# Layer norm, first-25-neighbour max aggregation, projection, ReLU and residual add

A Trainium2 kernel in raw Bass, and a series of changes to it. Each change is traced through the code, then its result is given.

The kernel takes the 8 × 1024 adjacency rows in 16 groups of 512, with a loop of four groups that is run ITERS - 1 times and then emitted once more with fixed numbers. For each group the tensor engine transposes the mask and forms prefix counts and ranks in PSUM, the scalar engine evacuates them, and the vector engine turns ranks into one-hot selectors. One-hot matmuls against a high and a low fp16 part of the normalised features pick neighbours into `picked`, and the vector engine keeps running maxima in `best`. Ranks above BASE are handled by late rounds, whose number is counted on the chip and loaded into registers by the tensor and vector engines. Every hand-over between the five engines is a counting semaphore with a hand-computed threshold, and GPSIMD does the centring, scaling and low fp16 part once per batch.

## The reference

~~~python
import numpy as np
import jax
import jax.numpy as jnp
def _softmax(x, axis=-1):
    return jax.nn.softmax(x, axis=axis)
def _gelu(x):
    return jax.nn.gelu(x, approximate=True)
def _silu(x):
    return jax.nn.silu(x)
def _sigmoid(x):
    return jax.nn.sigmoid(x)
def _layernorm(x, axis=-1, eps=1e-05):
    m = jnp.mean(x, axis=axis, keepdims=True)
    v = jnp.var(x, axis=axis, keepdims=True)
    return (x - m) / jnp.sqrt(v + eps)
def _scatter_add(tgt, idx, src, axis=0):
    return tgt.at[idx].add(src)
def _segment_sum(src, seg, n):
    return jax.ops.segment_sum(src, seg, n)
kernel_name = 'mk_adj_preln_d1_adj_r2_c5be2c'
def setup_inputs(seed: int=0):
    np.random.seed(seed)
    _w = jnp.asarray
    def _rec_inputs():
        import jax
        import jax.numpy as jnp
        _gk = jax.random.key(seed)
        x = -0.0005146 + 1 * jax.random.normal(jax.random.fold_in(_gk, 1), (8, 1024, 128), jnp.float32)
        _w = (1.0 + jnp.arange(1024, dtype=jnp.float32)) ** (-0.5)
        _w = _w / _w.mean()
        _pij = jnp.clip(0.015625 * _w[:, None] * _w[None, :], 0.0, 1.0)
        _a = jax.random.uniform(jax.random.fold_in(_gk, 2), (8, 1024, 1024)) < _pij
        adj = _a.astype(jnp.int32)
        return (x, adj)
    x, adj = _rec_inputs()
    def _L0_gnn_setup():
        import jax, jax.numpy as jnp
        import numpy as np
        B, N, C, OUT, S = (4, 1024, 128, 128, 25)
        DENSITY = 0.008
        key = jax.random.key(seed)
        kA, kX, kW = jax.random.split(key, 3)
        A = jax.random.bernoulli(kA, DENSITY, (B, N, N)).astype(jnp.int32)
        X = jax.random.normal(kX, (B, N, C), dtype=jnp.float32)
        W = jax.random.normal(kW, (2 * C, OUT), dtype=jnp.float32) * np.float32(1.0 / np.sqrt(2 * C))
        b = jnp.zeros((OUT,), dtype=jnp.float32)
        return {'A': A, 'X': X, 'W': W, 'b': b}
    _L0_gnn_all = _L0_gnn_setup()
    _L0_gnn_in = {k: v for k, v in _L0_gnn_all.items() if k in ('W', 'b')}
    del _L0_gnn_all
    return {'x': x, 'adj': adj, 'L0_gnn_W': _L0_gnn_in['W'], 'L0_gnn_b': _L0_gnn_in['b']}
def reference(x, adj, L0_gnn_W, L0_gnn_b):
    import jax
    import jax.numpy as jnp
    def _L0_gnn_ref(A, X, W, b):
        import jax, jax.numpy as jnp
        import numpy as np
        B, N, C, OUT, S = (4, 1024, 128, 128, 25)
        DENSITY = 0.008
        mask = A != 0
        neg_inf = jnp.float32(-jnp.inf)
        pri = -jnp.arange(N, dtype=jnp.float32)
        scores = jnp.where(mask, pri, neg_inf)
        vals, idx = jax.lax.top_k(scores, S)
        valid = vals > neg_inf
        feats = jax.vmap(lambda x, i: x[i])(X, idx)
        feats = jnp.where(valid[..., None], feats, neg_inf)
        agg = feats.max(axis=2)
        degree = mask.sum(axis=-1)
        agg = jnp.where((degree <= S)[..., None], jnp.maximum(agg, 0.0), agg)
        h = jnp.concatenate([X, agg], axis=-1)
        out = jax.nn.relu(jnp.einsum('bnf,fo->bno', h, W) + b)
        return out
    h = jnp.maximum(_layernorm(x, axis=-1), 0.0)
    x = x + _L0_gnn_ref(adj, h, L0_gnn_W, L0_gnn_b)
    return x
_drawn_inputs = setup_inputs
def setup_inputs(seed=0):
    import zlib
    import numpy as np
    out = dict(_drawn_inputs(seed))
    spreads = {'L0_gnn_b': (0.0, 0.1)}
    factors = {}
    for name, (base, spread) in spreads.items():
        noise = np.random.default_rng([zlib.crc32(name.encode()), seed]).standard_normal(out[name].shape)
        drawn = base * np.exp(spread * noise) if base else spread * noise
        out[name] = jnp.asarray(drawn.astype(out[name].dtype))
    for name, factor in factors.items():
        out[name] = (out[name] * factor).astype(out[name].dtype)
    return out
~~~

## The kernel

This version passes the check below.

~~~python
from contextlib import ExitStack
import concourse.bass as bass
from concourse import mybir
F32 = mybir.dt.float32
F16 = mybir.dt.float16
BF16 = mybir.dt.bfloat16
I32 = mybir.dt.int32
ALU = mybir.AluOpType
ACT = mybir.ActivationFunctionType
AX = mybir.AxisListType
P = 128
NEIGHBOURS = 25
BASE = 4
EPS = 1e-5
SCALE = 4096.0
BIG = 128.0
def build(nc, x, adj, W, b, out):
    B, N, C = x.shape
    K = N // P
    ROWS = 512
    Q = ROWS // P
    GROUPS = B * N // ROWS
    PER_BATCH = N // ROWS
    UNROLL = 2 * PER_BATCH
    ITERS = GROUPS // UNROLL
    PAIRS = K // 2
    HALF = K // 2
    PART = P // 4
    USES = BASE * PAIRS
    READ = USES - 2
    def spread_over(first, last):
        return [[k for k in range(K) if use == first + k * (last - first + 1) // K] for use in range(USES)]
    LATE_WITH, PREFIX_WITH, RANK_WITH = spread_over(5, 8), spread_over(5, 12), spread_over(9, 13)
    LATE_HOT_USES, COUNT_USE, MASK_USES = (10, 11), 9, (4, 9)
    STATS_USES, MOMENTS_USE, SPREAD_USE, GAIN_USE = (4, 5), 6, 7, 8
    CHAINS, LINK = 4, 2
    SKEWS = 16 * (2 * CHAINS - 1)
    TURNS = K // 2
    FIRST_RING = 2 * TURNS + K
    RING = 2 * K + TURNS
    LATE_AT, RANK_AT, TURN_AT = 0, K, 2 * K
    assert C == P and K == 8 and PER_BATCH == 2 and BASE == 4
    assert RING % 2 == 0 and FIRST_RING % 2 == 0
    adj_v = adj.rearrange("b (h p q) j -> (b h) p (q j)", p=P, q=Q)
    xres_v = x.rearrange("b (h p q) c -> (b h) p (q c)", p=P, q=Q)
    out_v = out.rearrange("b (h p q) c -> (b h) p (q c)", p=P, q=Q)
    x_v = x.rearrange("b (p k) c -> b p (k c)", k=K)
    with ExitStack() as ctx:
        def sb(name, shape, dt):
            return ctx.enter_context(nc.sbuf_tensor(name, shape, dt))
        def psum(name, shape, dt):
            return ctx.enter_context(nc.psum_tensor(name, shape, dt))
        def sem(name):
            return ctx.enter_context(nc.semaphore(name))
        ones = sb("ones", [P, P], BF16)
        eye = sb("eye", [P, P], BF16)
        eye32 = sb("eye32", [P, P], F32)
        upto = sb("upto", [P, P], BF16)
        before = sb("before", [P, P], BF16)
        rank_w = sb("rank_w", [P, P], BF16)
        minus_w = sb("minus_w", [P, P], BF16)
        numbers = sb("numbers", [P, 32], F32)
        numbers_i = sb("numbers_i", [P, 32], I32)
        half_w = sb("half_w", [P, P], BF16)
        half_ones = sb("half_ones", [P, P], BF16)
        late_bias = sb("late_bias", [P, K], F32)
        late_bias_i = sb("late_bias_i", [P, K], I32)
        bias_late = sb("bias_late", [P, 1], F32)
        bias_cut = sb("bias_cut", [P, 1], F32)
        bias_big = sb("bias_big", [P, 1], F32)
        bias_eps = sb("bias_eps", [P, 1], F32)
        bias_in = sb("bias_in", [3, C], F32)
        bias_part = sb("bias_part", [3, 3, C], BF16)
        bias_rest = sb("bias_rest", [3, 2, C], F32)
        bias_sum = sb("bias_sum", [3, 3, C], BF16)
        bias_parts = sb("bias_parts", [3, Q * C], BF16)
        w_in = sb("w_in", [P, 2, C], F32)
        w_scaled = sb("w_scaled", [P, 2, C], F32)
        adj_in = sb("adj_in", [P, 2, Q * N], I32)
        mask = sb("mask", [P, Q, N], BF16)
        mask_t = sb("mask_t", [P, K, ROWS], BF16)
        past = sb("past", [P, K, ROWS], BF16)
        rank = sb("rank", [P, 2, K, ROWS], BF16)
        late = sb("late", [P, K, ROWS], BF16)
        late_skew = sb("late_skew", [P, K, ROWS], BF16)
        late_rank = sb("late_rank", [P, K, ROWS], BF16)
        late_most = sb("late_most", [P, 1], F32)
        late_other = sb("late_other", [1, CHAINS], F32)
        late_rounds = sb("late_rounds", [P, 2], I32)
        hot = sb("hot", [P, 3, K, ROWS], F16)
        late_hot = sb("late_hot", [P, K, ROWS], F16)
        x_in = sb("x_in", [P, K, C], F32)
        stats = sb("stats", [P, K, 6], F32)
        moments = sb("moments", [P, K, 2], F32)
        held = sb("held", [P, 4], F32)
        spread = sb("spread", [P, K], F32)
        gain = sb("gain", [P, K], F32)
        h32 = sb("h32", [P, K, C], F32)
        h_hi = sb("h_hi", [P, 2, K, C], F16)
        h_lo = sb("h_lo", [P, 2, K, C], F16)
        hi_skew = sb("hi_skew", [P, 2, K, C], F16)
        lo_skew = sb("lo_skew", [P, 2, K, C], F16)
        h_t = sb("h_t", [P, 2, PER_BATCH, Q, P], F32)
        best = sb("best", [P, 2, 2, 2, ROWS], F32)
        agg_t = sb("agg_t", [P, ROWS], F32)
        xres = sb("xres", [P, 2, Q * C], F32)
        picked = [psum(f"picked{s}", [P, 2, ROWS], F32) for s in range(2)]
        ring = [psum(f"ring{s}", [P, ROWS], F32) for s in range(2)]
        ring16 = [r[:, :].bitcast(BF16).rearrange("p (k r) -> p k r", k=2) for r in ring]
        side = psum("side", [P, ROWS], F32)
        final = psum("final", [P, ROWS], F32)
        adj_loaded = [sem(f"adj_loaded{s}") for s in range(2)]
        xres_loaded = [sem(f"xres_loaded{s}") for s in range(2)]
        stored = [sem(f"stored{s}") for s in range(2)]
        x_loaded = sem("x_loaded")
        weights_loaded = sem("weights_loaded")
        bias_step = sem("bias_step")
        basics_made = sem("basics_made")
        consts_made = sem("consts_made")
        mask_made = sem("mask_made")
        ring_written = sem("ring_written")
        prefix_written = sem("prefix_written")
        past_made = sem("past_made")
        ring_read = sem("ring_read")
        late_made = sem("late_made")
        late_skewed = sem("late_skewed")
        h_skewed = sem("h_skewed")
        count_written = sem("count_written")
        late_reduced = sem("late_reduced")
        rounds_known = sem("rounds_known")
        hot_made = sem("hot_made")
        picked_written = sem("picked_written")
        picked_copied = sem("picked_copied")
        picked_read = sem("picked_read")
        late_hot_made = [sem(f"late_hot_made{s}") for s in range(2)]
        late_written = [sem(f"late_written{s}") for s in range(2)]
        late_read = [sem(f"late_read{s}") for s in range(2)]
        fold_step = sem("fold_step")
        agg_made = sem("agg_made")
        final_written = sem("final_written")
        result_made = sem("result_made")
        stats_made = sem("stats_made")
        moments_made = sem("moments_made")
        spread_made = sem("spread_made")
        gain_made = sem("gain_made")
        centred = sem("centred")
        normed_made = sem("normed_made")
        h_made = sem("h_made")
        lo_made = sem("lo_made")
        h_written = sem("h_written")
        h_turned = sem("h_turned")
        block = ctx.enter_context(nc.Block())
        def over_groups(eng, step):
            with eng.Fori(0, ITERS - 1) as it:
                for u in range(UNROLL):
                    step(it, u)
            for u in range(UNROLL):
                step(ITERS - 1, u)
        def g_of(it, u):
            return it * UNROLL + u
        def batch_of(it, u):
            return it * (UNROLL // PER_BATCH) + u // PER_BATCH
        def at_end(it, u, ahead):
            return isinstance(it, int) and it * UNROLL + u + ahead >= GROUPS
        def ring_of(it, u):
            skipped = TURNS if at_end(it, u, 1) else 0
            return (it * UNROLL + u) * RING + FIRST_RING - skipped
        @block.sync
        def _(sp):
            def load_adj(g, slot):
                sp.dma_start(adj_in[:, slot, :], adj_v[g]).then_inc(adj_loaded[slot], 16)
            def load_xres(g, slot):
                sp.dma_start(xres[:, slot, :], xres_v[g]).then_inc(xres_loaded[slot], 16)
            def load_x(batch):
                sp.dma_start(x_in[:, :, :].rearrange("p k c -> p (k c)"), x_v[batch]).then_inc(x_loaded, 16)
            def skew(dst, src, signal):
                for r in range(CHAINS):
                    turn = LINK * r
                    sp.dma_start(dst[r::CHAINS, turn:K, :], src[r::CHAINS, 0:K - turn, :]).then_inc(signal, 16)
                    if r:
                        sp.dma_start(dst[r::CHAINS, 0:turn, :], src[r::CHAINS, K - turn:K, :]).then_inc(signal, 16)
            def skew_late(g):
                sp.wait_ge(late_made, PAIRS * (g + 1))
                skew(late_skew, late, late_skewed)
            def skew_h(batch, slot):
                sp.wait_ge(h_made, 2 * batch + 2)
                skew(hi_skew[:, slot], h_hi[:, slot], h_skewed)
                sp.wait_ge(lo_made, batch + 1)
                skew(lo_skew[:, slot], h_lo[:, slot], h_skewed)
            load_adj(0, 0)
            load_x(0)
            load_adj(1, 1)
            sp.dma_start(w_in[:, :, :], W.rearrange("(s p) n -> p s n", p=P)).then_inc(weights_loaded, 16)
            for i in range(3):
                sp.dma_start(bias_in[i:i + 1, :], b.rearrange("(a n) -> a n", a=1)).then_inc(weights_loaded, 16)
            load_xres(0, 0)
            for g in (0, 1):
                sp.wait_ge(mask_made, Q * (g + 1))
                load_adj(g + 2, g)
            skew_h(0, 0)
            skew_late(0)
            def step(it, u):
                g = g_of(it, u)
                if not at_end(it, u, 1):
                    sp.wait_ge(result_made, g + 1)
                    load_xres(g + 1, (u + 1) % 2)
                if u % PER_BATCH == 0 and not at_end(it, u, PER_BATCH):
                    sp.wait_ge(normed_made, batch_of(it, u) + 1)
                    load_x(batch_of(it, u) + 1)
                if not at_end(it, u, 1):
                    skew_late(g + 1)
                    if u % PER_BATCH == PER_BATCH - 1:
                        skew_h(batch_of(it, u + 1), ((u + 1) // PER_BATCH) % 2)
                sp.wait_ge(result_made, g + 2)
                sp.dma_start(out_v[g], xres[:, u % 2, :]).then_inc(stored[u % 2], 16)
                sp.wait_ge(stored[u % 2], 16 * (it * (UNROLL // 2) + u // 2 + 1))
                if not at_end(it, u, 4):
                    load_adj(g + 4, u % 2)
            over_groups(sp, step)
        @block.gpsimd
        def _(pool):
            nc.gpsimd.memset(ones[:, :], 1.0).then_inc(basics_made, 1)
            nc.gpsimd.memset(eye32[:, :], 1.0).then_inc(basics_made, 1)
            nc.gpsimd.iota(numbers_i[:, :], pattern=[[1, 32]], base=0, channel_multiplier=0).then_inc(basics_made, 1)
            nc.gpsimd.iota(late_bias_i[:, :], pattern=[[0, CHAINS], [P, LINK]], base=1, channel_multiplier=1).then_inc(basics_made, 1)
            nc.gpsimd.memset(half_ones[:, :], 0.5).then_inc(basics_made, 1)
            nc.gpsimd.memset(bias_cut[:, :], -float(NEIGHBOURS)).then_inc(basics_made, 1)
            nc.gpsimd.memset(bias_big[:, :], -BIG).then_inc(basics_made, 1)
            nc.gpsimd.memset(bias_eps[:, :], EPS).then_inc(basics_made, 1)
            nc.gpsimd.memset(bias_late[:, :], -(BASE + 0.5)).then_inc(basics_made, 1)
            pool.wait_ge(basics_made, 9)
            line = dict(pattern=[[1, P]], channel_multiplier=-1, fill=0.0)
            nc.gpsimd.affine_select(out=eye[:, :], in_=ones[:, :], compare_op=ALU.is_equal, base=0, **line).then_inc(basics_made, 1)
            nc.gpsimd.affine_select(out=upto[:, :], in_=ones[:, :], compare_op=ALU.is_ge, base=0, **line).then_inc(basics_made, 1)
            nc.gpsimd.affine_select(out=before[:, :], in_=ones[:, :], compare_op=ALU.is_gt, base=0, **line).then_inc(basics_made, 1)
            nc.gpsimd.affine_select(out=eye32[:, :], in_=eye32[:, :], compare_op=ALU.is_equal, base=0, **line).then_inc(basics_made, 1)
            def low_part(batch, slot):
                pool.wait_ge(h_made, 2 * batch + 2)
                nc.gpsimd.tensor_tensor(h_lo[:, slot, :, :], h32[:, :, :], h_hi[:, slot, :, :], ALU.subtract).then_inc(lo_made, 1)
            def normalize(batch):
                pool.wait_ge(gain_made, 2 * batch + 2)
                mean = moments[:, :, 0:1].to_broadcast([P, K, C])
                nc.gpsimd.tensor_tensor(h32[:, :, :], x_in[:, :, :], mean, ALU.subtract).then_inc(centred, 1)
                pool.wait_ge(centred, batch + 1)
                scale = gain[:, :].unsqueeze(2).to_broadcast([P, K, C])
                nc.gpsimd.tensor_tensor(h32[:, :, :], h32[:, :, :], scale, ALU.mult).then_inc(normed_made, 1)
            normalize(0)
            low_part(0, 0)
            def step(it, u):
                g = g_of(it, u)
                if not at_end(it, u, 1):
                    if u % PER_BATCH == PER_BATCH - 1:
                        normalize(batch_of(it, u + 1))
                        low_part(batch_of(it, u + 1), ((u + 1) // PER_BATCH) % 2)
            over_groups(pool, step)
        @block.scalar
        def _(act):
            act.wait_ge(basics_made, 10)
            def turned_mask(at, n):
                act.wait_ge(ring_written, at + n + 1)
                nc.scalar.activation(mask_t[:, 2 * n:2 * n + 2, :], ring16[n % 2], ACT.Abs).then_inc(ring_read, 1)
            def make_mask(q, slot, loaded, turned):
                act.wait_ge(adj_loaded[slot], loaded)
                act.wait_ge(ring_written, turned)
                nc.scalar.activation(mask[:, q, :], adj_in[:, slot, q * N:(q + 1) * N], ACT.Sign).then_inc(mask_made, 1)
            def stage(at, k, dst, bias):
                act.wait_ge(ring_written, at + k + 1)
                nc.scalar.activation(dst[:, k, :], ring[k % 2][:, :], ACT.Relu, bias=bias).then_inc(ring_read, 1)
            def find_past(g, k):
                act.wait_ge(prefix_written, g * K + k + 1)
                nc.scalar.activation(past[:, k, :], side[:, :], ACT.Relu, bias=bias_cut[:, 0:1]).then_inc(past_made, 1)
            def find_late(p, s, ranked):
                act.wait_ge(ring_read, ranked)
                nc.scalar.activation(late[:, 2 * p:2 * p + 2, :], rank[:, s, 2 * p:2 * p + 2, :], ACT.Sign,
                                     bias=bias_late[:, 0:1]).then_inc(late_made, 1)
            def spreads(batch):
                act.wait_ge(moments_made, K * batch + K)
                nc.scalar.activation(spread[:, :], moments[:, :, 1], ACT.Sqrt, bias=bias_eps[:, 0:1]).then_inc(spread_made, 1)
            def relu_parts(batch, slot):
                act.wait_ge(normed_made, batch + 1)
                nc.scalar.activation(h_hi[:, slot, :, :], h32[:, :, :], ACT.Relu).then_inc(h_made, 1)
                act.wait_ge(h_made, 2 * batch + 1)
                nc.scalar.activation(h32[:, :, :], h32[:, :, :], ACT.Relu).then_inc(h_made, 1)
            def turned_h(batch, slot):
                dst = h_t[:, slot, :, :, :].rearrange("c h q (a n) -> c n q h a", n=2)
                for n, bank in enumerate((side, final)):
                    act.wait_ge(h_written, 2 * batch + n + 1)
                    nc.scalar.copy(dst[:, n, :, :, :],
                                   bank[:, :].rearrange("c (q h a) -> c q h a", q=Q, h=PER_BATCH)).then_inc(h_turned, 1)
            def first_maxima(g, s, half):
                act.wait_ge(picked_written, g * USES + s + 1)
                nc.scalar.copy(best[:, half, s, :, :], picked[s][:, :, :]).then_inc(picked_copied, 1)
            for n in range(TURNS):
                turned_mask(0, n)
            spreads(0)
            relu_parts(0, 0)
            for k in range(K):
                find_past(0, k)
                if k:
                    stage(TURNS, k - 1, rank[:, 0], bias_big[:, 0:1])
            stage(TURNS, K - 1, rank[:, 0], bias_big[:, 0:1])
            turned_h(0, 0)
            find_late(0, 0, FIRST_RING - TURNS)
            act.wait_ge(consts_made, 5)
            for s in range(2):
                first_maxima(0, s, 0)
            for p in range(1, PAIRS):
                find_late(p, 0, FIRST_RING - TURNS)
            for n in range(TURNS):
                turned_mask(FIRST_RING - TURNS, n)
            def step(it, u):
                g = g_of(it, u)
                at = ring_of(it, u)
                more = not at_end(it, u, 1)
                new_batch = more and u % PER_BATCH == PER_BATCH - 1
                batch, slot = batch_of(it, u + 1), ((u + 1) // PER_BATCH) % 2
                for use in range(PAIRS, USES):
                    if use in MASK_USES and not at_end(it, u, 2):
                        make_mask(MASK_USES.index(use), u % 2, 16 * (it * (UNROLL // 2) + u // 2 + 2), at)
                    for k in LATE_WITH[use]:
                        stage(at + LATE_AT, k, late_rank, late_bias[:, k:k + 1])
                    for k in PREFIX_WITH[use] if more else []:
                        find_past(g + 1, k)
                    for k in RANK_WITH[use] if more else []:
                        stage(at + RANK_AT, k, rank[:, (u + 1) % 2], bias_big[:, 0:1])
                    if use == SPREAD_USE and new_batch:
                        spreads(batch)
                if new_batch:
                    relu_parts(batch, slot)
                if more:
                    for p in range(PAIRS):
                        find_late(p, (u + 1) % 2, at + RANK_AT + 2 * p + 2)
                if new_batch:
                    turned_h(batch, slot)
                if not at_end(it, u, 2):
                    for q in range(len(MASK_USES), Q):
                        make_mask(q, u % 2, 16 * (it * (UNROLL // 2) + u // 2 + 2), at)
                if more:
                    for s in range(2):
                        first_maxima(g + 1, s, (u + 1) % 2)
                if not at_end(it, u, 2):
                    for n in range(TURNS):
                        turned_mask(at + TURN_AT, n)
            over_groups(act, step)
        @block.tensor
        def _(pe):
            def take(at):
                if not isinstance(at, int) or at >= 2:
                    pe.wait_ge(ring_read, at - 1)
            def turn_mask(g, at, n):
                if n == 0:
                    pe.wait_ge(mask_made, Q * (g + 1))
                take(at + n)
                for j in range(2):
                    for q in range(Q):
                        last = nc.tensor.transpose(ring16[n % 2][:, j, q * P:(q + 1) * P], mask[:, q, 2 * n + j::K], eye[:, :])
                last.then_inc(ring_written, 1)
            def accumulate(at, k, terms):
                take(at + k)
                for i, (w, m) in enumerate(terms):
                    last = nc.tensor.matmul(ring[k % 2][:, :], w[:, :], m, start=(i == 0), stop=(i == len(terms) - 1))
                last.then_inc(ring_written, 1)
            def lower_sums(turned):
                for k in range(K):
                    if k % 2 == 0:
                        pe.wait_ge(ring_read, turned + k // 2 + 1)
                    nc.tensor.matmul(side[:, :], before[:, :], mask_t[:, k, :], start=(k == 0), stop=(k == K - 1))
            def prefix_sums(g, k):
                if k:
                    pe.wait_ge(past_made, g * K + k)
                nc.tensor.matmul(side[:, :], eye[:, :], mask_t[:, k, :], start=False, stop=True,
                                 skip_group_check=True).then_inc(prefix_written, 1)
            def ranks(g, at, k):
                pe.wait_ge(past_made, g * K + k + 1)
                accumulate(at, k, [(rank_w, mask_t[:, k, :]), (minus_w, past[:, k, :])])
            def late_ranks(g, at, k):
                if k == 0:
                    pe.wait_ge(late_skewed, SKEWS * (g + 1))
                terms = [(half_w, late_skew[:, k, :])]
                if k % LINK:
                    terms.append((half_ones, late_skew[:, k - 1, :]))
                accumulate(at, k, terms)
            def count(g):
                pe.wait_ge(result_made, g + 1)
                for i in range(LINK):
                    for c in range(CHAINS):
                        last = nc.tensor.matmul(final[c * PART:(c + 1) * PART, :], half_ones[:, 0:PART], late_skew[:, LINK * c + i, :],
                                                start=(i == 0), stop=(i == LINK - 1))
                last.then_inc(count_written, 1)
            def turn_h(batch, first):
                pe.wait_ge(h_made, 2 * batch + 2)
                for n, bank in enumerate((side, final)):
                    if n == 1 and not first:
                        pe.wait_ge(rounds_known, 2 * batch)
                    for j in range(4):
                        last = nc.tensor.transpose(bank[:, j * P:(j + 1) * P], h32[:, 4 * n + j, :], eye32[:, :])
                    last.then_inc(h_written, 1)
            def pick(dst, hi, lo, k, onehot, slot, start, stop):
                nc.tensor.matmul(dst, hi[:, slot, k, :], onehot, start=start, stop=False)
                return nc.tensor.matmul(dst, lo[:, slot, k, :], onehot, start=False, stop=stop)
            def pick_pair(g, use, slot):
                t, p = use // PAIRS, use % PAIRS
                if p == 0:
                    pe.wait_ge(hot_made, g * BASE + t + 1)
                if use in (2, 3):
                    pe.wait_ge(picked_copied, g * 2 + use - 1)
                if use > 3:
                    pe.wait_ge(picked_read, g * READ + use - 3)
                for j in range(2):
                    last = pick(picked[p % 2][:, j, :], h_hi, h_lo, 2 * p + j, hot[:, t % 3, 2 * p + j, :], slot, True, True)
                last.then_inc(picked_written, 1)
            def project(g, it, u, new_batch):
                slot = (u // PER_BATCH) % 2
                pe.wait_ge(result_made, g + 1)
                if u % PER_BATCH == 0:
                    pe.wait_ge(h_turned, 2 * batch_of(it, u) + 2)
                if new_batch:
                    pe.wait_ge(h_turned, 2 * batch_of(it, u + 1) + 2)
                part = u % PER_BATCH
                nc.tensor.matmul(final[:, :], ones[0:3, :], bias_parts[:, :], start=True, stop=False)
                for q in range(Q):
                    nc.tensor.matmul(final[:, q * C:(q + 1) * C], h_t[:, slot, part, q, :], w_scaled[:, 0, :],
                                     start=False, stop=False)
                pe.wait_ge(agg_made, g + 1)
                for q in range(Q):
                    last = nc.tensor.matmul(final[:, q * C:(q + 1) * C], agg_t[:, q * P:(q + 1) * P], w_scaled[:, 1, :],
                                            start=False, stop=(q == Q - 1))
                last.then_inc(final_written, 1)
            rounds_done = pe.alloc_register("pe_rounds_done")
            pe.reg_mov(rounds_done, 0)
            pe.wait_ge(basics_made, 10)
            for n in range(TURNS):
                turn_mask(0, 0, n)
            pe.wait_ge(basics_made, 13)
            lower_sums(0)
            pe.wait_ge(consts_made, 5)
            for k in range(K):
                prefix_sums(0, k)
                if k:
                    ranks(0, TURNS, k - 1)
            ranks(0, TURNS, K - 1)
            turn_h(0, True)
            pe.wait_ge(lo_made, 1)
            for use in range(PAIRS):
                pick_pair(0, use, 0)
            for n in range(TURNS):
                turn_mask(1, FIRST_RING - TURNS, n)
            pe.wait_ge(h_turned, 2)
            pe.wait_ge(consts_made, 10)
            def step(it, u):
                g = g_of(it, u)
                at = ring_of(it, u)
                more = not at_end(it, u, 1)
                slot = (u // PER_BATCH) % 2
                next_slot = ((u + 1) // PER_BATCH) % 2
                new_batch = more and u % PER_BATCH == PER_BATCH - 1
                done = pe.snap(rounds_done)
                for use in range(PAIRS, USES):
                    if use == USES - 1 and u % PER_BATCH == 0:
                        pe.wait_ge(h_skewed, 2 * SKEWS * (batch_of(it, u) + 1))
                    pick_pair(g, use, slot)
                    if use == PAIRS and more:
                        lower_sums(at - TURNS)
                    for k in LATE_WITH[use]:
                        late_ranks(g, at + LATE_AT, k)
                    if K - 1 in LATE_WITH[use]:
                        count(g)
                    for k in PREFIX_WITH[use] if more else []:
                        prefix_sums(g + 1, k)
                    for k in RANK_WITH[use] if more else []:
                        ranks(g + 1, at + RANK_AT, k)
                if new_batch:
                    turn_h(batch_of(it, u + 1), False)
                pe.wait_ge(rounds_known, 1)
                pe.wait_ge(rounds_known, g + 1)
                n = pe.value_load(late_rounds[0:1, u % 2:u % 2 + 1], min_val=1, max_val=NEIGHBOURS)
                with pe.Fori(0, n) as r:
                    for s in range(2):
                        pe.wait_ge(picked_read, (g + 1) * READ - 1 + s)
                        pe.wait_ge(late_hot_made[s], done + (r + (g + 1)))
                        pe.wait_ge(late_read[s], done + r + 1)
                        for j in range(2):
                            for i in range(LINK):
                                k = s * HALF + j * LINK + i
                                last = pick(picked[s][:, j, :], hi_skew, lo_skew, k, late_hot[:, k, :], slot, i == 0, i == LINK - 1)
                        last.then_inc(late_written[s], 1)
                pe.reg_add(rounds_done, rounds_done, n)
                if more:
                    done = pe.snap(rounds_done)
                    if new_batch:
                        pe.wait_ge(lo_made, batch_of(it, u + 1) + 1)
                    for use in (0, 1):
                        pe.wait_ge(late_read[use], done + 1)
                        pick_pair(g + 1, use, next_slot)
                if not at_end(it, u, 2):
                    turn_mask(g + 2, at + TURN_AT, 0)
                if more:
                    pick_pair(g + 1, 2, next_slot)
                if not at_end(it, u, 2):
                    turn_mask(g + 2, at + TURN_AT, 1)
                if more:
                    pick_pair(g + 1, 3, next_slot)
                if not at_end(it, u, 2):
                    turn_mask(g + 2, at + TURN_AT, 2)
                    turn_mask(g + 2, at + TURN_AT, 3)
                project(g, it, u, new_batch)
            over_groups(pe, step)
        @block.vector
        def _(dve):
            def make_mask(q, slot, loaded, turned):
                dve.wait_ge(adj_loaded[slot], loaded)
                if turned is not None:
                    dve.wait_ge(ring_written, turned)
                nc.vector.tensor_scalar(mask[:, q, :], adj_in[:, slot, q * N:(q + 1) * N], 0.0, None,
                                        ALU.not_equal).then_inc(mask_made, 1)
            def stats_of(batch, classes):
                dve.wait_ge(x_loaded, 16 * batch + 16)
                for k in classes:
                    nc.vector.bn_stats(stats[:, k, :], x_in[:, k, :]).then_inc(stats_made, 1)
            def moments_of(batch):
                dve.wait_ge(stats_made, K * (batch + 1))
                nc.vector.memset(held[:, 3:4], 0.0)
                for k in range(K):
                    nc.vector.bn_aggr(moments[:, k, :], stats[:, k, :]).then_inc(moments_made, 1)
            def make_gain(batch):
                dve.wait_ge(spread_made, batch + 1)
                nc.vector.reciprocal(gain[:, :], spread[:, :]).then_inc(gain_made, 1)
                dve.wait_ge(gain_made, 2 * batch + 1)
                nc.vector.tensor_scalar(gain[:, :], gain[:, :], SCALE, None, ALU.mult).then_inc(gain_made, 1)
            def make_hot(t, s):
                nc.vector.tensor_scalar(hot[:, (t - 1) % 3, :, :], rank[:, s, :, :], float(t), None,
                                        ALU.is_equal).then_inc(hot_made, 1)
            def count_rounds(g, s):
                dve.wait_ge(count_written, g + 1)
                nc.vector.tensor_reduce(late_most[:, :], final[:, :], AX.X, ALU.max).then_inc(late_reduced, 1)
                dve.wait_ge(late_reduced, (CHAINS + 1) * g + 1)
                for c in range(CHAINS):
                    nc.vector.tensor_scalar(late_other[:, c:c + 1], late_most[c * PART:c * PART + 1, :], LINK * P / 2, 1.0, ALU.add,
                                            ALU.max).then_inc(late_reduced, 1)
                dve.wait_ge(late_reduced, (CHAINS + 1) * (g + 1))
                nc.vector.tensor_reduce(late_rounds[0:1, s:s + 1], late_other[:, :], AX.X, ALU.max).then_inc(rounds_known, 1)
            def take_pair(g, use, half):
                s = use % 2
                if use < PAIRS:
                    dve.wait_ge(picked_copied, 2 * g + s + 1)
                dve.wait_ge(picked_written, g * USES + use + 1)
                nc.vector.tensor_tensor(best[:, half, s, :, :], picked[s][:, :, :], best[:, half, s, :, :],
                                        ALU.max).then_inc(picked_read, 1)
            def make_late_hot(i, which):
                part = slice(i * HALF, (i + 1) * HALF)
                nc.vector.tensor_scalar(late_hot[:, part, :], late_rank[:, part, :], which, None,
                                        ALU.is_equal).then_inc(late_hot_made[i], 1)
            def finish_group(g, s, loaded):
                dve.wait_ge(final_written, g + 1)
                dve.wait_ge(xres_loaded[s], loaded)
                nc.vector.scalar_tensor_tensor(out=xres[:, s, :], in0=final[:, :], scalar=0.0, in1=xres[:, s, :],
                                               op0=ALU.max, op1=ALU.add).then_inc(result_made, 1)
            rounds_done = dve.alloc_register("dve_rounds_done")
            dve.reg_mov(rounds_done, 0)
            for i, opened in enumerate((result_made, late_read[0], late_read[1])):
                nc.vector.memset(held[:, i:i + 1], 0.0).then_inc(opened, 1)
            for q in range(Q):
                make_mask(q, 0, 16, None)
            stats_of(0, range(K))
            moments_of(0)
            dve.wait_ge(basics_made, 13)
            nc.vector.tensor_copy(numbers[:, :], numbers_i[:, :]).then_inc(consts_made, 1)
            nc.vector.scalar_tensor_tensor(out=rank_w[:, :], in0=eye[:, :], scalar=BIG, in1=upto[:, :], op0=ALU.mult,
                                           op1=ALU.add).then_inc(consts_made, 1)
            nc.vector.tensor_scalar(late_bias[:, :], late_bias_i[:, :], 0.5, -BIG / 2, ALU.mult, ALU.add).then_inc(consts_made, 1)
            dve.wait_ge(consts_made, 2)
            nc.vector.tensor_scalar(half_w[:, :], rank_w[:, :], 0.5, None, ALU.mult).then_inc(consts_made, 1)
            nc.vector.tensor_scalar(minus_w[:, :], eye[:, :], -BIG, None, ALU.mult).then_inc(consts_made, 1)
            make_gain(0)
            for q in range(Q):
                make_mask(q, 1, 16, TURNS)
            dve.wait_ge(ring_read, FIRST_RING - TURNS)
            make_hot(1, 0)
            make_hot(2, 0)
            dve.wait_ge(weights_loaded, 64)
            nc.vector.tensor_scalar(w_scaled[:, :, :], w_in[:, :, :], 1.0 / SCALE, None, ALU.mult).then_inc(consts_made, 1)
            rest = bias_in
            for i in range(3):
                nc.vector.tensor_copy(bias_part[:, i, :], rest[:, :]).then_inc(bias_step, 1)
                dve.wait_ge(bias_step, 2 * i + 1)
                if i < 2:
                    nc.vector.tensor_tensor(bias_rest[:, i, :], rest[:, :], bias_part[:, i, :], ALU.subtract).then_inc(bias_step, 1)
                    rest = bias_rest[:, i, :]
                    dve.wait_ge(bias_step, 2 * i + 2)
            nc.vector.tensor_scalar(bias_sum[:, 0, :], bias_part[:, 0, :], eye32[0:3, 0:1], None, ALU.mult).then_inc(bias_step, 1)
            for i in (1, 2):
                dve.wait_ge(bias_step, 5 + i)
                nc.vector.scalar_tensor_tensor(out=bias_sum[:, i, :], in0=bias_part[:, i, :], scalar=eye32[0:3, i:i + 1],
                                               in1=bias_sum[:, i - 1, :], op0=ALU.mult, op1=ALU.add).then_inc(bias_step, 1)
            dve.wait_ge(bias_step, 8)
            for q in range(Q):
                nc.vector.tensor_copy(bias_parts[:, q * C:(q + 1) * C], bias_sum[:, 2, :]).then_inc(consts_made, 1)
            take_pair(0, 2, 0)
            make_hot(3, 0)
            take_pair(0, 3, 0)
            def step(it, u):
                g, s = g_of(it, u), u % 2
                at = ring_of(it, u)
                more = not at_end(it, u, 1)
                new_batch = more and u % PER_BATCH == PER_BATCH - 1
                batch = batch_of(it, u + 1)
                for use in range(PAIRS, USES):
                    t, p = use // PAIRS, use % PAIRS
                    take_pair(g, use, s)
                    if use == 5:
                        make_hot(BASE, s)
                    if use == COUNT_USE:
                        count_rounds(g, s)
                    if use in LATE_HOT_USES:
                        dve.wait_ge(ring_read, at + RANK_AT)
                        make_late_hot(LATE_HOT_USES.index(use), numbers[:, 1:2])
                    if use in STATS_USES and new_batch:
                        half = STATS_USES.index(use)
                        stats_of(batch, range(half * HALF, (half + 1) * HALF))
                    if use == MOMENTS_USE and new_batch:
                        moments_of(batch)
                    if use == GAIN_USE and new_batch:
                        make_gain(batch)
                if more:
                    dve.wait_ge(ring_read, at + TURN_AT)
                    make_hot(1, 1 - s)
                done = dve.snap(rounds_done)
                dve.wait_ge(rounds_known, 1)
                dve.wait_ge(rounds_known, g + 1)
                n = dve.value_load(late_rounds[0:1, s:s + 1], min_val=1, max_val=NEIGHBOURS)
                with dve.Fori(0, n) as r:
                    for i in range(2):
                        dve.wait_ge(late_written[i], done + r + 1)
                        nc.vector.tensor_tensor(best[:, s, i, :, :], picked[i][:, :, :], best[:, s, i, :, :],
                                                ALU.max).then_inc(late_read[i], 1)
                        make_late_hot(i, numbers[:, bass.ds(r + 2, 1)])
                dve.reg_add(rounds_done, rounds_done, n)
                done = dve.snap(rounds_done)
                for i in range(2):
                    dve.wait_ge(late_read[i], done + 1)
                nc.vector.tensor_tensor(best[:, s, 0, :, :], best[:, s, 0, :, :], best[:, s, 1, :, :], ALU.max).then_inc(fold_step, 1)
                dve.wait_ge(fold_step, g + 1)
                nc.vector.tensor_tensor(agg_t[:, :], best[:, s, 0, 0, :], best[:, s, 0, 1, :], ALU.max).then_inc(agg_made, 1)
                if more:
                    make_hot(2, 1 - s)
                    take_pair(g + 1, 2, 1 - s)
                    make_hot(3, 1 - s)
                if more:
                    take_pair(g + 1, 3, 1 - s)
                finish_group(g, s, 16 * (it * (UNROLL // 2) + u // 2 + 1))
            over_groups(dve, step)
_INS = ["x", "adj", "L0_gnn_W", "L0_gnn_b"]
def kernel(**inputs):
    import numpy as _np
    import concourse.bacc as _bacc
    from concourse import mybir as _mybir
    from concourse.bass_utils import run_bass_kernel_spmd as _run
    nc = _bacc.Bacc("TRN2", target_bir_lowering=False, num_devices=1)
    arrays, args = {}, []
    for name in _INS:
        a = _np.ascontiguousarray(inputs[name])
        arrays[f"in_{name}_dram"] = a
        args.append(nc.dram_tensor(f"in_{name}_dram", a.shape, _mybir.dt.from_np(a.dtype), kind="ExternalInput").ap())
    shape = inputs["x"].shape
    args.append(nc.dram_tensor("out_0_dram", shape, _mybir.dt.float32, kind="ExternalOutput").ap())
    build(nc, *args)
    r = _run(nc, [arrays], core_ids=[0])
    return r.results[0]["out_0_dram"]
~~~

## The check

Each version is built for the chip and then run in the instruction-level simulator with its race detector on. The run must end, and the outputs must be finite and agree with the reference within bounds. A version can fail by a data race (a PSUM bank conflict among them), a semaphore race, a deadlock, NaN or inf, wrong values, a read of memory that it has not written, or a refusal by the build. The simulator fills memory that was never written with NaN and refuses most reads of bytes that still belong to an earlier tile.

## Change 1, to the kernel above

This one passes the check and is taken as given; some later changes start from it.

~~~diff
--- before.py
+++ after.py
@@ -426,6 +426,16 @@
                     last = nc.tensor.matmul(final[:, q * C:(q + 1) * C], agg_t[:, q * P:(q + 1) * P], w_scaled[:, 1, :],
                                             start=False, stop=(q == Q - 1))
                 last.then_inc(final_written, 1)
+            def late_round(g, done, r, slot):
+                for s in range(2):
+                    pe.wait_ge(picked_read, (g + 1) * READ - 1 + s)
+                    pe.wait_ge(late_hot_made[s], done + r + 1)
+                    pe.wait_ge(late_read[s], done + r + 1)
+                    for j in range(2):
+                        for i in range(LINK):
+                            k = s * HALF + j * LINK + i
+                            last = pick(picked[s][:, j, :], hi_skew, lo_skew, k, late_hot[:, k, :], slot, i == 0, i == LINK - 1)
+                    last.then_inc(late_written[s], 1)
             rounds_done = pe.alloc_register("pe_rounds_done")
             pe.reg_mov(rounds_done, 0)
             pe.wait_ge(basics_made, 10)
~~~

## Change 2, on top of change 1

~~~diff
--- before.py
+++ after.py
@@ -86,6 +86,7 @@
         late_rank = sb("late_rank", [P, K, ROWS], BF16)
         late_most = sb("late_most", [P, 1], F32)
         late_other = sb("late_other", [1, CHAINS], F32)
+        late_half = sb("late_half", [1, 1], F32)
         late_rounds = sb("late_rounds", [P, 2], I32)
         hot = sb("hot", [P, 3, K, ROWS], F16)
         late_hot = sb("late_hot", [P, K, ROWS], F16)
@@ -127,6 +128,8 @@
         h_skewed = sem("h_skewed")
         count_written = sem("count_written")
         late_reduced = sem("late_reduced")
+        late_folded = sem("late_folded")
+        late_halved = sem("late_halved")
         rounds_known = sem("rounds_known")
         hot_made = sem("hot_made")
         picked_written = sem("picked_written")
@@ -246,8 +249,28 @@
                 nc.gpsimd.tensor_tensor(h32[:, :, :], h32[:, :, :], scale, ALU.mult).then_inc(normed_made, 1)
             normalize(0)
             low_part(0, 0)
+            most_due = pool.alloc_register("pool_most_due")
+            others_due = pool.alloc_register("pool_others_due")
+            pool.reg_mov(most_due, 0)
+            pool.reg_mov(others_due, 0)
+            def fold_count(s):
+                pool.reg_add(most_due, most_due, 1)
+                pool.reg_add(others_due, others_due, CHAINS)
+                pool.wait_ge(late_reduced, 1)
+                pool.wait_ge(late_reduced, most_due)
+                for c in range(CHAINS):
+                    nc.gpsimd.tensor_scalar(late_other[:, c:c + 1], late_most[c * PART:c * PART + 1, :], LINK * P / 2 - 1, 1.0, ALU.add,
+                                            ALU.max).then_inc(late_folded, 1)
+                pool.wait_ge(late_folded, CHAINS)
+                pool.wait_ge(late_folded, others_due)
+                nc.gpsimd.tensor_scalar(late_half[:, :], late_other[:, 0:1], late_other[:, 1:2], late_other[:, 2:3], ALU.max,
+                                        ALU.max).then_inc(late_halved, 1)
+                pool.wait_ge(late_halved, 1)
+                pool.wait_ge(late_halved, most_due)
+                nc.gpsimd.tensor_scalar(late_rounds[0:1, s:s + 1], late_half[:, :], late_other[:, 3:4], None, ALU.max).then_inc(rounds_known, 1)
             def step(it, u):
                 g = g_of(it, u)
+                fold_count(u % 2)
                 if not at_end(it, u, 1):
                     if u % PER_BATCH == PER_BATCH - 1:
                         normalize(batch_of(it, u + 1))
@@ -540,15 +563,9 @@
             def make_hot(t, s):
                 nc.vector.tensor_scalar(hot[:, (t - 1) % 3, :, :], rank[:, s, :, :], float(t), None,
                                         ALU.is_equal).then_inc(hot_made, 1)
-            def count_rounds(g, s):
+            def count_rounds(g):
                 dve.wait_ge(count_written, g + 1)
                 nc.vector.tensor_reduce(late_most[:, :], final[:, :], AX.X, ALU.max).then_inc(late_reduced, 1)
-                dve.wait_ge(late_reduced, (CHAINS + 1) * g + 1)
-                for c in range(CHAINS):
-                    nc.vector.tensor_scalar(late_other[:, c:c + 1], late_most[c * PART:c * PART + 1, :], LINK * P / 2, 1.0, ALU.add,
-                                            ALU.max).then_inc(late_reduced, 1)
-                dve.wait_ge(late_reduced, (CHAINS + 1) * (g + 1))
-                nc.vector.tensor_reduce(late_rounds[0:1, s:s + 1], late_other[:, :], AX.X, ALU.max).then_inc(rounds_known, 1)
             def take_pair(g, use, half):
                 s = use % 2
                 if use < PAIRS:
@@ -556,6 +573,10 @@
                 dve.wait_ge(picked_written, g * USES + use + 1)
                 nc.vector.tensor_tensor(best[:, half, s, :, :], picked[s][:, :, :], best[:, half, s, :, :],
                                         ALU.max).then_inc(picked_read, 1)
+            def take_late(s, i, done, r):
+                dve.wait_ge(late_written[i], done + r + 1)
+                nc.vector.tensor_tensor(best[:, s, i, :, :], picked[i][:, :, :], best[:, s, i, :, :],
+                                        ALU.max).then_inc(late_read[i], 1)
             def make_late_hot(i, which):
                 part = slice(i * HALF, (i + 1) * HALF)
                 nc.vector.tensor_scalar(late_hot[:, part, :], late_rank[:, part, :], which, None,
@@ -620,7 +641,7 @@
                     if use == 5:
                         make_hot(BASE, s)
                     if use == COUNT_USE:
-                        count_rounds(g, s)
+                        count_rounds(g)
                     if use in LATE_HOT_USES:
                         dve.wait_ge(ring_read, at + RANK_AT)
                         make_late_hot(LATE_HOT_USES.index(use), numbers[:, 1:2])
@@ -640,11 +661,13 @@
                 n = dve.value_load(late_rounds[0:1, s:s + 1], min_val=1, max_val=NEIGHBOURS)
                 with dve.Fori(0, n) as r:
                     for i in range(2):
-                        dve.wait_ge(late_written[i], done + r + 1)
-                        nc.vector.tensor_tensor(best[:, s, i, :, :], picked[i][:, :, :], best[:, s, i, :, :],
-                                                ALU.max).then_inc(late_read[i], 1)
+                        take_late(s, i, done, r)
                         make_late_hot(i, numbers[:, bass.ds(r + 2, 1)])
                 dve.reg_add(rounds_done, rounds_done, n)
+                done = dve.snap(rounds_done)
+                for i in range(2):
+                    take_late(s, i, done, 0)
+                dve.reg_add(rounds_done, rounds_done, 1)
                 done = dve.snap(rounds_done)
                 for i in range(2):
                     dve.wait_ge(late_read[i], done + 1)
~~~

The change moves the fold of `late_most` into a GPSIMD `fold_count` that subtracts one from the count, and adds a `take_late` pass after the vector engine's late loop. Two things are to be checked: whether `late_written` receives an increment for every `take_late` that waits on it, and whether `fold_count` can finish each group before any wait on `rounds_known` depends on it.

`late_written[s]` is raised only inside the tensor engine's `with pe.Fori(0, n) as r:`, once per round and half; `late_round` has no call. Group 0 therefore yields n increments. The vector engine loads the same n, passes thresholds 1 to n in its loop, adds n to `rounds_done` and snaps `done` = n. Then `take_late(s, i, done, 0)` waits for n + 1.

The tensor engine meanwhile finds `late_read` at n + 1 as it needs, issues the next picks and mask turns, and reaches `pe.wait_ge(agg_made, g + 1)` in `project`. `agg_made` becomes 1 only in a vector instruction that comes after the stalled `take_late`. The next increment of `late_written` lies in group 1's loop, behind `project`. The circle is closed in group 0.

`fold_count` needs `late_reduced` at 1, raised at use 9, before either engine waits on `rounds_known`, so that place holds. The subtracted one would also drop the last rank from the tensor engine's rounds when a chain has two or more, but the stall comes first.

Verdict: it deadlocks.

Result: the version deadlocked.

~~~text
DeadlockException: Deadlock detected!
simulate(): machine quiescent with 28 timeline(s) still parked — deadlock:
  core 0 I-2072: parked on DeviceAcquire { device: Engine { engine: PE, component: WAIT_STAGE }, role: OTHER, parts: DeviceParts { mask: 65535, mode: 0 } }
  core 0 I-2072: parked on SemWait { wait: SyncWait { sync_type: semaphore, id: 135, ant_name: Some("agg_made"), wait_mode: sem_ge_reg, wait_value: None, wait_reg: Some("PE_tmp_1713") }, receive_overhead_ns: 29 }
  core 0 I-2073: parked on DeviceAcquire { device: Engine { engine: PE, component: WAIT_STAGE }, role: OTHER, parts: DeviceParts { mask: 65535, mode: 0 } }
  core 0 I-2074: parked on DeviceAcquire { device: Engine { engine: PE, component: WAIT_STAGE }, role: OTHER, parts: DeviceParts { mask: 65535, mode: 0 } }
[cut]
~~~

## Change 3, to the kernel above

~~~diff
--- before.py
+++ after.py
@@ -86,6 +86,7 @@
         late_rank = sb("late_rank", [P, K, ROWS], BF16)
         late_most = sb("late_most", [P, 1], F32)
         late_other = sb("late_other", [1, CHAINS], F32)
+        late_half = sb("late_half", [1, 1], F32)
         late_rounds = sb("late_rounds", [P, 2], I32)
         hot = sb("hot", [P, 3, K, ROWS], F16)
         late_hot = sb("late_hot", [P, K, ROWS], F16)
@@ -127,6 +128,8 @@
         h_skewed = sem("h_skewed")
         count_written = sem("count_written")
         late_reduced = sem("late_reduced")
+        late_folded = sem("late_folded")
+        late_halved = sem("late_halved")
         rounds_known = sem("rounds_known")
         hot_made = sem("hot_made")
         picked_written = sem("picked_written")
@@ -246,11 +249,33 @@
                 nc.gpsimd.tensor_tensor(h32[:, :, :], h32[:, :, :], scale, ALU.mult).then_inc(normed_made, 1)
             normalize(0)
             low_part(0, 0)
+            most_due = pool.alloc_register("pool_most_due")
+            others_due = pool.alloc_register("pool_others_due")
+            pool.reg_mov(most_due, 0)
+            pool.reg_mov(others_due, 0)
+            def fold_count(s):
+                pool.reg_add(most_due, most_due, 1)
+                pool.reg_add(others_due, others_due, CHAINS)
+                pool.wait_ge(late_reduced, 1)
+                pool.wait_ge(late_reduced, most_due)
+                for c in range(CHAINS):
+                    nc.gpsimd.tensor_scalar(late_other[:, c:c + 1], late_most[c * PART:c * PART + 1, :], LINK * P / 2, 1.0, ALU.add,
+                                            ALU.max).then_inc(late_folded, 1)
+                pool.wait_ge(late_folded, CHAINS)
+                pool.wait_ge(late_folded, others_due)
+                nc.gpsimd.tensor_scalar(late_half[:, :], late_other[:, 0:1], late_other[:, 1:2], late_other[:, 2:3], ALU.max,
+                                        ALU.max).then_inc(late_halved, 1)
+                pool.wait_ge(late_halved, 1)
+                pool.wait_ge(late_halved, most_due)
+                nc.gpsimd.tensor_scalar(late_rounds[0:1, s:s + 1], late_half[:, :], late_other[:, 3:4], None, ALU.max).then_inc(rounds_known, 1)
             def step(it, u):
                 g = g_of(it, u)
                 if not at_end(it, u, 1):
                     if u % PER_BATCH == PER_BATCH - 1:
                         normalize(batch_of(it, u + 1))
+                fold_count(u % 2)
+                if not at_end(it, u, 1):
+                    if u % PER_BATCH == PER_BATCH - 1:
                         low_part(batch_of(it, u + 1), ((u + 1) // PER_BATCH) % 2)
             over_groups(pool, step)
         @block.scalar
@@ -530,15 +555,9 @@
             def make_hot(t, s):
                 nc.vector.tensor_scalar(hot[:, (t - 1) % 3, :, :], rank[:, s, :, :], float(t), None,
                                         ALU.is_equal).then_inc(hot_made, 1)
-            def count_rounds(g, s):
+            def count_rounds(g):
                 dve.wait_ge(count_written, g + 1)
                 nc.vector.tensor_reduce(late_most[:, :], final[:, :], AX.X, ALU.max).then_inc(late_reduced, 1)
-                dve.wait_ge(late_reduced, (CHAINS + 1) * g + 1)
-                for c in range(CHAINS):
-                    nc.vector.tensor_scalar(late_other[:, c:c + 1], late_most[c * PART:c * PART + 1, :], LINK * P / 2, 1.0, ALU.add,
-                                            ALU.max).then_inc(late_reduced, 1)
-                dve.wait_ge(late_reduced, (CHAINS + 1) * (g + 1))
-                nc.vector.tensor_reduce(late_rounds[0:1, s:s + 1], late_other[:, :], AX.X, ALU.max).then_inc(rounds_known, 1)
             def take_pair(g, use, half):
                 s = use % 2
                 if use < PAIRS:
@@ -610,7 +629,7 @@
                     if use == 5:
                         make_hot(BASE, s)
                     if use == COUNT_USE:
-                        count_rounds(g, s)
+                        count_rounds(g)
                     if use in LATE_HOT_USES:
                         dve.wait_ge(ring_read, at + RANK_AT)
                         make_late_hot(LATE_HOT_USES.index(use), numbers[:, 1:2])
~~~

The change moves the fold of `late_most` from the vector engine into a GPSIMD `fold_count`, called between `normalize` and `low_part`. Two things are to be checked: whether the waits of `normalize`, `fold_count` and `low_part` in this order form no cycle with `rounds_known` and `h_made`, and whether `late_most`, `late_other` and `late_rounds` are rewritten only after their earlier readers finish.

At group 1, `normalize` waits for `gain_made` at 4, raised at use 8, and `fold_count` for `late_reduced` at 2, raised at use 9. `low_part` waits for `h_made` at 4, from `relu_parts`, which needs `normed_made` at 2 and not `rounds_known`. No cycle forms. `late_folded` is awaited before `rounds_known` rises, and the vector engine awaits `rounds_known` before its next `count_rounds`, so the count buffers hold too.

What decides is between `normalize` and `fold_count`. The multiply into `h32` covers 128 partitions and raises `normed_made`, on which GPSIMD never waits. For c = 1, `fold_count` reads `late_most[c * PART:c * PART + 1, :]`, partition 32, into partition 0, and core 0 does the reading.

The Trainium skill's GPSIMD engine page says consecutive Pool instructions are no barrier between cores. The wait on `late_reduced` adds none: `normed_made` at 2 is first awaited in `relu_parts`, after the scalar engine's use loop. Core 0 may read partition 32 while core 2, which owns partitions 32-47, still reads them for the multiply, an unordered clash.

Verdict: it fails with a data race.

Result: the version failed with a data race.

~~~text
RaceCondition: Serialization hazard (Pool instruction with Q7 core 2 reading SBUF partitions 32-47 then Pool instruction with Q7 core 0 reading SBUF partitions 32-47): the earlier instruction is Pool instruction #29 and engine Pool is only synchronized with Pool instructions through #28 when the current instruction issues; two Q7 cores both reading, or both writing, the same 16 SBUF partitions at the same time can corrupt data and hang the Pool engine (seen on trn2 hardware). Make the Pool engine wait for the earlier instruction's completion before it issues the current one.
Earlier instruction:
[cut]
~~~

## Change 4, on top of change 1

~~~diff
--- before.py
+++ after.py
@@ -485,16 +485,11 @@
                 pe.wait_ge(rounds_known, g + 1)
                 n = pe.value_load(late_rounds[0:1, u % 2:u % 2 + 1], min_val=1, max_val=NEIGHBOURS)
                 with pe.Fori(0, n) as r:
-                    for s in range(2):
-                        pe.wait_ge(picked_read, (g + 1) * READ - 1 + s)
-                        pe.wait_ge(late_hot_made[s], done + (r + (g + 1)))
-                        pe.wait_ge(late_read[s], done + r + 1)
-                        for j in range(2):
-                            for i in range(LINK):
-                                k = s * HALF + j * LINK + i
-                                last = pick(picked[s][:, j, :], hi_skew, lo_skew, k, late_hot[:, k, :], slot, i == 0, i == LINK - 1)
-                        last.then_inc(late_written[s], 1)
+                    late_round(g, done, r, slot)
                 pe.reg_add(rounds_done, rounds_done, n)
+                done = pe.snap(rounds_done)
+                late_round(g, done, 0, slot)
+                pe.reg_add(rounds_done, rounds_done, 1)
                 if more:
                     done = pe.snap(rounds_done)
                     if new_batch:
@@ -545,7 +540,7 @@
                 nc.vector.tensor_reduce(late_most[:, :], final[:, :], AX.X, ALU.max).then_inc(late_reduced, 1)
                 dve.wait_ge(late_reduced, (CHAINS + 1) * g + 1)
                 for c in range(CHAINS):
-                    nc.vector.tensor_scalar(late_other[:, c:c + 1], late_most[c * PART:c * PART + 1, :], LINK * P / 2, 1.0, ALU.add,
+                    nc.vector.tensor_scalar(late_other[:, c:c + 1], late_most[c * PART:c * PART + 1, :], LINK * P / 2 - 1, 1.0, ALU.add,
                                             ALU.max).then_inc(late_reduced, 1)
                 dve.wait_ge(late_reduced, (CHAINS + 1) * (g + 1))
                 nc.vector.tensor_reduce(late_rounds[0:1, s:s + 1], late_other[:, :], AX.X, ALU.max).then_inc(rounds_known, 1)
@@ -556,6 +551,10 @@
                 dve.wait_ge(picked_written, g * USES + use + 1)
                 nc.vector.tensor_tensor(best[:, half, s, :, :], picked[s][:, :, :], best[:, half, s, :, :],
                                         ALU.max).then_inc(picked_read, 1)
+            def take_late(s, i, done, r):
+                dve.wait_ge(late_written[i], done + r + 1)
+                nc.vector.tensor_tensor(best[:, s, i, :, :], picked[i][:, :, :], best[:, s, i, :, :],
+                                        ALU.max).then_inc(late_read[i], 1)
             def make_late_hot(i, which):
                 part = slice(i * HALF, (i + 1) * HALF)
                 nc.vector.tensor_scalar(late_hot[:, part, :], late_rank[:, part, :], which, None,
@@ -640,11 +639,13 @@
                 n = dve.value_load(late_rounds[0:1, s:s + 1], min_val=1, max_val=NEIGHBOURS)
                 with dve.Fori(0, n) as r:
                     for i in range(2):
-                        dve.wait_ge(late_written[i], done + r + 1)
-                        nc.vector.tensor_tensor(best[:, s, i, :, :], picked[i][:, :, :], best[:, s, i, :, :],
-                                                ALU.max).then_inc(late_read[i], 1)
+                        take_late(s, i, done, r)
                         make_late_hot(i, numbers[:, bass.ds(r + 2, 1)])
                 dve.reg_add(rounds_done, rounds_done, n)
+                done = dve.snap(rounds_done)
+                for i in range(2):
+                    take_late(s, i, done, 0)
+                dve.reg_add(rounds_done, rounds_done, 1)
                 done = dve.snap(rounds_done)
                 for i in range(2):
                     dve.wait_ge(late_read[i], done + 1)
~~~

The change lowers the looped late-round count by one, floored at one, and runs one further round after the loop on the tensor and vector engines. Two things are to be checked: whether the `late_hot_made`, `late_written` and `late_read` thresholds match the increments across groups, and whether the further round reads a `late_hot` whose result leaves `best` correct for every count.

Per group, both engines now run n looped rounds and one more, and both add n and then 1 to `rounds_done`. `late_hot_made[i]` gains one at use 10 + i and one per looped round, also n + 1. With `done` the sum over earlier groups, round r needs `done + r + 1`, which is exactly the increment of the selector it reads; the further round needs `done` + n + 1, the last one made. `late_written` gains n + 1 against the same thresholds. `late_read` opens at 1, so `done + r + 1` means every earlier round was taken, and the closing waits for `done + 1` cover the further round.

A chain with L late neighbours gives `late_most` = L - 128, and `LINK * P / 2 - 1` is 127, so n = max(L - 1, 1) for the largest L. Round r uses number r + 1, and the last `make_late_hot` in the loop used n + 1. Ranks 1 to max(L, 2) are thus picked. Where L is 0 or 1, the absent ranks pick 0, and `best` holds maxima of values after `ACT.Relu`, so nothing changes.

Verdict: it passes the check.

Result: the version passed the check.
